# A change to a kernel

A Trainium2 kernel in raw Bass. Each change is traced through the code before it is run; then its result is given, and at the end why.

## The inputs

From the reference program:

~~~python
kernel_name = 'mk_adaln_d2_jaxref_r8_89b478'
~~~

The reference program's inputs, by name, type and shape:

~~~text
L0_attn_hidden_states: float32 [16, 256, 128]
L0_attn_Wq: float32 [128, 128]
L0_attn_bq: float32 [128]
L0_attn_Wk: float32 [128, 128]
L0_attn_bk: float32 [128]
L0_attn_Wv: float32 [128, 128]
L0_attn_bv: float32 [128]
L0_attn_Wo: float32 [128, 128]
L0_attn_bo: float32 [128]
L0_ffn_Wqkv: float32 [6, 128, 3072]
L0_ffn_q_scale: float32 [6, 64]
L0_ffn_k_scale: float32 [6, 64]
L0_ffn_Wo: float32 [6, 1024, 128]
L0_ffn_ln_g: float32 [6, 128]
L0_ffn_ln_b: float32 [6, 128]
L0_ffn_W1: float32 [6, 128, 682]
L0_ffn_b1: float32 [6, 682]
L0_ffn_W2: float32 [6, 341, 128]
L0_ffn_b2: float32 [6, 128]
L0_c: float32 [16, 128]
L0_wmod: float32 [128, 768]
L1_attn_in_proj_w: float32 [128, 512]
L1_attn_conv_w: float32 [256, 1, 4]
L1_attn_conv_b: float32 [256]
L1_attn_x_proj_w: float32 [256, 96]
L1_attn_dt_proj_w: float32 [64, 256]
L1_attn_dt_proj_b: float32 [256]
L1_attn_A_log: float32 [256, 16]
L1_attn_D_param: float32 [256]
L1_attn_out_proj_w: float32 [256, 128]
L1_ffn_W: float32 [128, 128]
L1_ffn_b: float32 [128]
L1_ffn_lora_down: float32 [4, 100]
L1_ffn_lora_up: float32 [50, 4]
L1_ffn_down_aux: float32 [100, 128]
L1_ffn_up_aux: float32 [128, 50]
L1_c: float32 [16, 128]
L1_wmod: float32 [128, 768]
~~~

## The kernel

This version passes the check below. Parts that the changes do not touch are left out, as marked.

~~~python
from contextlib import ExitStack
import numpy as np
import concourse.bass as bass
from concourse import mybir
F32 = mybir.dt.float32
BF16 = mybir.dt.bfloat16
F32R = mybir.dt.float32r
ALU = mybir.AluOpType
ACT = mybir.ActivationFunctionType
AX = mybir.AxisListType
P = 128
NB, NT = 16, 256
TT = NT // P
H0, D0 = 16, 8
HB, DB = 16, 64
INNER = HB * DB
WIN = 32
# ... lines 18 to 20 left out
NS, CH, RANK, TAPS = 16, 256, 64, 4
# ... lines 22 to 25 left out
KEYS = P + WIN
MASKED = -1e30
def wait(engine, semaphore, value):
    if isinstance(value, int) and value <= 0:
        return
    engine.wait_ge(semaphore, value)
# ... lines 32 to 34 left out
    def sb(self, name, shape, dtype=F32):
        return self.stack.enter_context(self.nc.sbuf_tensor(f"{self.stage}_{name}", shape, dtype))
    def sems(self, names):
        return [self.stack.enter_context(self.nc.semaphore(f"{self.stage}_{name}")) for name in names.split()]
# ... lines 39 to 75 left out
        for half in range(2):
# ... lines 77 to 177 left out
    def __init__(self, s, name, xn=None):
# ... lines 179 to 182 left out
        self.xn = s.sb(name + "_xn", [P, TT, P]) if xn is None else xn
        self.moment, self.var_ready, self.rstd_ready, self.normed = s.sems(
            " ".join(f"{name}_{x}" for x in ("moment", "var_ready", "rstd_ready", "normed")))
def layernorm_stats(nc, dve, ln, src, n):
    for tt in range(TT):
        last = nc.vector.bn_stats(ln.st[:, tt], src[:, tt])
# ... lines 189 to 191 left out
    for tt in range(TT):
        last = nc.vector.bn_aggr(ln.mv[:, tt], ln.st[:, tt])
# ... lines 194 to 196 left out
def layernorm_pool(nc, pool, ln, g, n):
    pool.wait_ge(ln.var_ready, n + 1)
    nc.gpsimd.tensor_tensor(ln.rstd[:], ln.var[:], g.neg_half[:, 0:TT], ALU.pow).then_inc(ln.rstd_ready, 1)
def layernorm_apply(nc, dve, ln, src, n):
    dve.wait_ge(ln.rstd_ready, n + 1)
    for tt in range(TT):
        last = nc.vector.tensor_scalar(ln.xn[:, tt], src[:, tt], ln.mv[:, tt, 0:1], ln.rstd[:, tt:tt + 1], ALU.subtract, ALU.mult)
# ... lines 204 to 208 left out
QM_PIECES = 4
class StepA:
    def __init__(self, n, odd, front, heads, tail, last):
        self.n, self.odd, self.front, self.heads, self.tail, self.last = n, odd, front, heads, tail, last
# ... lines 213 to 222 left out
def phase_a(nc, g, d, ps):
    with ExitStack() as stack:
# ... lines 225 to 230 left out
        s.Pr = s.sb("Pr", [P, 4, TT, NT]); s.PT = s.sb("PT", [P, 4, TT, NT])
# ... lines 232 to 236 left out
        s.s_done, s.max_done, s.exp_done, s.t_done, s.pt_act, s.pt_dve, s.pv_done, s.rinv_ready = s.sems(
            "s_done max_done exp_done t_done pt_act pt_dve pv_done rinv_ready")
# ... lines 239 to 242 left out
        S_BANK, T_BANK, O_BANK, FRONT_BANK, TAIL_BANK = (0, 1), (2, 3), (4, 5), 6, 7
# ... lines 244 to 266 left out
        def _(dve):
            def body(step):
                n, f, t, u = step.n, step.n + 1, step.n - 1, step.n - 2
                pf = 1 - step.odd
# ... lines 271 to 326 left out
        def _(pool):
            def body(step):
                n, f, t = step.n, step.n + 1, step.n - 1
                pf = 1 - step.odd
                if step.front:
                    layernorm_pool(nc, pool, s.l1, g, f)
                    heads = H0 // QM_PIECES
# ... lines 334 to 345 left out
        def _(act):
            def body(step):
                n, f, t, u = step.n, step.n + 1, step.n - 1, step.n - 2
                pf = 1 - step.odd
# ... lines 350 to 384 left out
        def _(pe):
            def body(step):
                n, f, t, u = step.n, step.n + 1, step.n - 1, step.n - 2
                pf, pa = 1 - step.odd, step.odd
                for slot in range(SLOTS):
# ... lines 390 to 447 left out
                    if k is not None:
                        wait_pt(pe, item, k)
                        if k == 0:
                            pe.wait_ge(s.v_ready, item + 1)
                            wait(pe, s.o_ready, item - 1)
# ... lines 453 to 459 left out
                        last.then_inc(s.pv_done, 1)
            phase_a_steps(pe, body)
ITEMS = DEPTH * NB
WCHUNKS = 6
RAW = 3
# ... lines 465 to 489 stand in the diff
        if attn and slot in LATE_SLOT:
            uses.append(("tr", LATE_SLOT[slot]))
        if front and slot in TRANSPOSE_SLOT:
# ... lines 493 to 496 left out
class Step:
    def __init__(self, n, odd, front, tail, ffn, half=None, convert=False):
        self.n, self.odd, self.front, self.tail, self.ffn, self.convert = n, odd, front, tail, ffn, convert
# ... lines 500 to 504 left out
        else:
            self.attn = True
            self.uses = self.uses_before = spare_uses(True, True, True, True)
            start = sum(len(spare_uses(*stages_of(i))) for i in range(-1, 2))
            self.halves, self.first = every * half, start + (every if odd else 0) - 2 * every
    def spare(self, use):
        i = self.first + self.uses.index(use)
        return i % 2, self.halves + i // 2
    def spare_of_before(self, use):
        i = self.first - len(self.uses_before) + self.uses_before.index(use)
        return i % 2, self.halves + i // 2
def phase_b_steps(engine, body):
    def whole(n):
        stages = stages_of(n)
        items = [divmod(n + d, NB) if there else None for d, there in zip((1, 0, -1, -2), stages)]
        body(Step(n, n % 2, items[0], items[2], items[3], convert=n == -1))
    def inner(l):
        with engine.Fori(1, NB // 2 - 1) as pair:
            n, half = NB * l + 2 * pair + 1, NB // 2 * l + pair
# ... lines 524 to 527 left out
    with engine.Fori(0, DEPTH - 1) as l:
        inner(l)
        n, half = NB * l + NB - 1, NB // 2 * l + NB // 2 - 1
# ... lines 531 to 537 left out
def phase_b(nc, g, d, ps):
    with ExitStack() as stack:
        s = Store(nc, stack, "b")
        s.Wraw = s.sb("Wraw", [P, RAW, 512])
        s.Whi = s.sb("Whi", [P, 3 * INNER], F32R); s.Wlo = s.sb("Wlo", [P, 3 * INNER], F32R)
        s.Wo = s.sb("Wo", [P, INNER // P, P]); s.W1 = s.sb("W1", [P, 2 * FF]); s.W2 = s.sb("W2", [P, 3, P])
# ... lines 544 to 552 stand in the diff
        s.rrep = s.sb("rrep", [P, TT, 4, DB]); s.rb = s.sb("rb", [P, 2, NT]); s.oT = s.sb("oT", [P, HPAIRS, NT])
        s.lp = s.sb("lp", [P, 7]); s.lnp = s.sb("lnp", [P, 2])
        s.xs2 = s.sb("xs2", [P, NT]); s.xtok = s.sb("xtok", [P, TT, P]); s.xnT = s.sb("xnT", [P, NT])
        s.ha = s.sb("ha", [P, 3, NT]); s.hgate = s.sb("hgate", [P, 3, NT])
        s.ff = LayerNorm(s, "ff", s.xtok)
# ... lines 558 to 565 stand in the diff
        s.normed = s.sems("normed_0 normed_1")
        s.spare_full = s.sems("spare_full_0 spare_full_1")
        s.spare_free = s.sems("spare_free_0 spare_free_1")
        block = stack.enter_context(nc.Block())
        S_BANK, F_BANK, T_BANK, O_BANK, SPARE = (0, 1), (2, 3), 4, 5, (6, 7)
        OWN, BEFORE = slice(P + WIN, P + KEYS), slice(P, P + WIN)
        def pair_at(step, slot, lag):
            if (slot - lag) % 2:
                return None, None
            p = (slot - lag) // 2
# ... lines 576 to 587 stand in the diff
                for c in pieces:
                    wait(sp, s.w_ready, WCHUNKS * l + c + 1 - RAW)
                    sp.dma_start(s.Wraw[:, c % RAW], d["L0_ffn_Wqkv"][l, :, c * 512:(c + 1) * 512]).then_inc(s.wqkv_in[c % RAW], 16)
            for l in range(DEPTH):
                load_chunks(l, range(RAW if l == 0 else WCHUNKS))
                if l:
                    sp.wait_ge(s.shifted, NB * l)
                sp.dma_start(s.Wo[:], d["L0_ffn_Wo"][l].rearrange("(c p) n -> p c n", p=P)).then_inc(s.wo_in, 16)
# ... lines 596 to 610 left out
        def _(pe):
            def body(step):
                n, f, t, u = step.n, step.n + 1, step.n - 1, step.n - 2
                pf, pa = 1 - step.odd, step.odd
                def take_spare(use):
                    bank, uses = step.spare(use)
                    wait(pe, s.spare_free[bank], uses)
                    return ps[:, SPARE[bank]]
                def give_spare(use, last):
                    last.then_inc(s.spare_full[step.spare(use)[0]], 1)
                def read_out(bank_uses):
                    bank, uses = bank_uses
                    pe.wait_ge(s.spare_free[bank], uses + 1)
# ... lines 624 to 630 stand in the diff
                    give_spare(("tr", which), last)
                def values(slot):
                    item, p = pair_at(step, slot, PAIR_PV)
                    if p is None:
                        return
                    pe.wait_ge(s.pt_ready, HPAIRS * item + p + 1)
                    pe.wait_ge(s.before_ready, HPAIRS * item + p + 1)
                    if p == 0:
                        pe.wait_ge(s.act_front, len(PIECES) * (item + 1))
                    if p % 2 == 0:
                        wait(pe, s.onorm, GROUPS * item + p // 2)
# ... lines 642 to 662 stand in the diff
                        q, k = s.qkT[:, pa, p], s.qkT[:, pa, INNER // P + p]
                        for j in range(2):
                            side = slice(j * DB, (j + 1) * DB)
                            nc.tensor.matmul(ps[:, S_BANK[j], WIN:KEYS], q[side, 0:P], k[side, 0:P], start=False, stop=False, skip_group_check=True)
                        for j in range(2):
                            side = slice(j * DB, (j + 1) * DB)
# ... lines 669 to 674 stand in the diff
                        if slot == 0:
                            pe.wait_ge(s.xs_ready, f + 1)
                        if tt == 0:
                            pe.wait_ge(s.w_ready, WCHUNKS * step.front[0] + c + 1)
                        wait(pe, s.act_front, N * f + slot - 1)
                        if slot - 2 in QK:
                            pe.wait_ge(s.dve_uv, N_QK * f + QK.index(slot - 2) + 1)
                        rows, cols = slice(tt * P, (tt + 1) * P), slice(c * 512, (c + 1) * 512)
# ... lines 683 to 697 stand in the diff
                        pe.wait_ge(s.rrep_ready, GROUPS * item + i + 1)
                        for p in range(2):
                            for tt in range(TT):
                                last = nc.tensor.transpose(bank[:, p * NT + tt * P:p * NT + (tt + 1) * P],
                                                           s.rrep[:, tt, 2 * p:2 * p + 2].rearrange("p j e -> p (j e)"), g.ident[:])
# ... lines 703 to 715 stand in the diff
                            for tt in range(TT):
                                last = nc.tensor.transpose(bank[:, tt * P:(tt + 1) * P], s.xs2[:, tt * P:(tt + 1) * P], g.ident[:])
                            give_spare(("xt", 0), last)
                        if slot == XN_SLOT:
                            bank = take_spare(("xn", 0))
                            pe.wait_ge(s.ff.normed, t + 1)
# ... lines 722 to 724 left out
                    if step.ffn is not None:
# ... lines 726 to 737 left out
                        if slot == W2_SLOT:
                            bank = take_spare(("w2", 0))
                            pe.wait_ge(s.w2_in, 32 * lu + 32)
                            pe.wait_ge(s.hg_ready, u + 1)
# ... lines 742 to 748 stand in the diff
                        transpose_qk(f, TRANSPOSE_SLOT[slot])
            phase_b_steps(pe, body)
        @block.scalar
        def _(act):
            act.wait_ge(s.zeroed, 1)
            def body(step):
                n, f, t, u = step.n, step.n + 1, step.n - 1, step.n - 2
                pf, pa = 1 - step.odd, step.odd
                def full_spare(use):
                    bank, uses = step.spare(use)
                    act.wait_ge(s.spare_full[bank], uses + 1)
                    return bank
                def store_qk(parity, which):
                    tt, four = which
# ... lines 763 to 765 left out
                def exps(slot):
                    if not step.attn or slot % 2:
                        return
                    p = slot // 2
                    act.wait_ge(s.max_done, HPAIRS * n + p + 1)
                    wait(act, s.t_done, HPAIRS * n + p - 1)
                    wait(act, s.before_ready, HPAIRS * n + p - 1)
                    for j in range(2):
                        h = 2 * p + j
                        nc.scalar.activation(s.Pr[:, p % 2, j, 0:P], ps[:, S_BANK[j], WIN:KEYS], ACT.Exp,
                                             bias=s.nm[:, h, 0:1], accum_out=s.ssum[:, h, 0:1])
                        last = nc.scalar.activation(s.Pr[:, p % 2, j, P:], ps[:, S_BANK[j], KEYS:2 * KEYS], ACT.Exp,
                                                    bias=s.nm[:, h, 1:2], accum_out=s.ssum[:, h, 1:2])
                    last.then_inc(s.exp_done, 1)
                for slot in range(SLOTS):
                    if step.convert:
                        for c in ((0, 1) if slot == 0 else (slot + 1,) if slot < WCHUNKS - 1 else ()):
                            act.wait_ge(s.wqkv_in[c % RAW], 16 * (WCHUNKS // RAW) * step.front[0] + 16 * (c // RAW) + 16)
# ... lines 784 to 789 stand in the diff
                        if c < 4:
                            i = QK.index(slot)
                            wait(act, s.dve_red, N_QK * f + i - 1)
                            nc.scalar.activation(s.sq[:, i % 2], ps[:, F_BANK[slot % 2]], ACT.Square).then_inc(s.act_front, 1)
# ... lines 794 to 811 stand in the diff
                        nc.scalar.activation(s.rb[:], ps[:, SPARE[bank]].rearrange("p (a t) -> p a t", a=2), ACT.Copy).then_inc(s.spare_free[bank], 1)
                    if step.tail is not None:
                        if slot == XN_SLOT:
                            bank = full_spare(("xn", 0))
                            act.wait_ge(s.lnp_ready, t + 1)
                            nc.scalar.activation(s.xnT[:], ps[:, SPARE[bank], 0:NT], ACT.Identity, bias=s.lnp[:, 1:2],
                                                 scale=s.lnp[:, 0:1]).then_inc(s.spare_free[bank], 1)
                    if step.ffn is not None:
                        if slot in W1_SLOT:
# ... lines 821 to 825 left out
                            nc.scalar.activation(s.ha[0:width, c], ps[0:width, SPARE[bank], 0:NT], ACT.Identity,
                                                 bias=s.lp[0:width, 1 + c:2 + c]).then_inc(s.spare_free[bank], 1)
                        if slot == GELU_SLOT:
                            for c in range(3):
                                b, uses = step.spare(("w1", c))
                                act.wait_ge(s.spare_free[b], uses + 1)
# ... lines 832 to 834 left out
                    if step.front is not None and slot in TRANSPOSE_SLOT:
                        if slot == min(TRANSPOSE_SLOT):
                            wait(act, s.s_done, HPAIRS * (f - 1))
                        store_qk(pf, TRANSPOSE_SLOT[slot])
            phase_b_steps(act, body)
        @block.vector
# ... lines 841 to 847 stand in the diff
            dve.sem_inc(s.x_ready, NB)
            lower, upper = slice(0, P // 2), slice(P // 2, P)
            def split_input(item, parity, src):
                dve.wait_ge(s.x_ready, item + 1)
                wait(dve, s.proj_done, len(PIECES) * (item - 1))
                own, shifted = g.xT[lower, bass.ds(src, NT)], g.xT[upper, bass.ds(src, NT - 1)]
                nc.vector.tensor_scalar_mul(s.xhi[lower, parity], own, 1.0)
                nc.vector.tensor_scalar_mul(s.xhi[upper, parity, 1:NT], shifted, 1.0).then_inc(s.xhi_done, 1)
                dve.wait_ge(s.xhi_done, item + 1)
                nc.vector.tensor_tensor(s.xlo[lower, parity], own, s.xhi[lower, parity].bitcast(F32), ALU.subtract)
                nc.vector.tensor_tensor(s.xlo[upper, parity, 1:NT], shifted, s.xhi[upper, parity, 1:NT].bitcast(F32), ALU.subtract).then_inc(s.xs_ready, 1)
            def body(step):
                n, f, t, u = step.n, step.n + 1, step.n - 1, step.n - 2
                def full_spare(use):
                    bank, uses = step.spare(use)
                    dve.wait_ge(s.spare_full[bank], uses + 1)
                    return bank
# ... lines 865 to 869 left out
                if step.tail is not None:
                    lt, dst = known(step.tail[0]), known(step.tail[1] * NT)
                    x_lower, x_upper, x_all = g.xT[lower, bass.ds(dst, NT)], g.xT[upper, bass.ds(dst, NT - 1)], g.xT[:, bass.ds(dst, NT)]
                if step.ffn is not None:
# ... lines 874 to 929 stand in the diff
                        sin = g.rotab[:, bass.ds(lf, 1), 2 * which + 1, tt]
                        nc.vector.tensor_tensor(s.w[:, tt, c * 512:(c + 1) * 512].rearrange("p (h e) -> p h e", e=DB),
                                                ps[:, F_BANK[slot % 2]].rearrange("p (h e) -> p h e", e=DB),
                                                g.rotab[:, bass.ds(lf, 1), 2 * which, tt].broadcast_to((P, 8, DB)), ALU.mult)
                        for z in range(2):
                            last = nc.vector.tensor_tensor(turned[:, :, z], raw[:, :, 1 - z],
                                                           sin[:, :, z * (DB // 2):(z + 1) * (DB // 2)].broadcast_to((P, 8, DB // 2)), ALU.mult)
# ... lines 937 to 952 stand in the diff
                            dve.wait_ge(s.spare_free[bank], step.spare(("xt", 0))[1] + 1)
                            layernorm_stats(nc, dve, s.ff, s.xtok, t)
# ... lines 955 to 967 stand in the diff
                        bank = full_spare(("w2", 0))
                        nc.vector.scalar_tensor_tensor(out=x_end, in0=ps[:, SPARE[bank], 0:NT], scalar=s.lp[:, 0:1], in1=x_end,
                                                       op0=ALU.add, op1=ALU.add).then_inc(s.spare_free[bank], 1)
                        dve.wait_ge(s.spare_free[bank], step.spare(("w2", 0))[1] + 1)
# ... lines 972 to 975 left out
        def _(pool):
            def body(step):
                f, t, u = step.n + 1, step.n - 1, step.n - 2
                for slot in range(SLOTS):
                    if step.front is not None and slot in QK:
                        tt, c = PIECES[slot]
                        i = QK.index(slot)
# ... lines 983 to 1004 stand in the diff
SCAN_SLOT = {5: 0, 9: 1}
C_SLOT = {8 + i: i for i in range(PAIRS)}
# ... lines 1007 to 1018 left out
        self.n, self.odd, self.inner, self.delta, self.states, self.tail, self.store = n, odd, inner, delta, states, tail, store
# ... lines 1020 to 1029 left out
def phase_c(nc, g, d, ps, out):
    with ExitStack() as stack:
# ... lines 1032 to 1049 left out
        s.zb_ready, s.abs_done, s.exp_done, s.sp_done, s.delta_ready, s.du_ready, s.dA_ready, s.b_full, s.c_full = s.sems(
            "zb_ready abs_done exp_done sp_done delta_ready du_ready dA_ready b_full c_full")
# ... lines 1052 to 1057 left out
        B_BANK, C_BANK, Y_BANK, F_BANK, G_BANK, TAIL_BANK = (0, 1), (2, 3), 4, 5, 6, 7
# ... lines 1059 to 1084 left out
        def _(dve):
# ... lines 1086 to 1093 left out
            def body(step):
# ... lines 1095 to 1105 left out
                for slot in range(SLOTS):
# ... lines 1107 to 1139 left out
                    if step.states and slot in SCAN_SLOT:
                        half = SCAN_SLOT[slot]
# ... lines 1142 to 1176 left out
        def _(pool):
            def body(step):
# ... lines 1179 to 1182 left out
                for slot in range(SLOTS):
# ... lines 1184 to 1186 left out
                    if step.states:
                        for j, is_c, i in copies(slot):
                            rows = s.rows[:, j % 2]
# ... lines 1190 to 1204 left out
        def _(act):
            act.wait_ge(s.zeroed, 1)
            act.sem_inc(s.stored, 16)
            def body(step):
# ... lines 1209 to 1212 left out
                for slot in range(SLOTS):
# ... lines 1214 to 1248 left out
                    if step.delta and slot in FACTOR_SLOT:
                        if slot == min(FACTOR_SLOT):
                            act.wait_ge(s.delta_ready, f + 1)
                        for j in range(*FACTOR_SLOT[slot]):
                            half, c, i = j // NS, j % NS // (NS // 2), j // NS * (NS // 2) + j % (NS // 2)
# ... lines 1254 to 1375 left out
        g.ident = g.sb("ident", [P, P]); g.neg_half = g.sb("neg_half", [P, 2 * HB])
# ... lines 1377 to 1380 left out
        ps = stack.enter_context(nc.psum_tensor("ps", [P, 8, 512], F32))
# ... lines 1382 to 1398 left out
    half = np.arange(0, DB, 2, dtype=np.float32)
# ... lines 1400 to 1427 left out
~~~

## The check

Each version is built for the chip and then run in the instruction-level simulator with its race detector on. The run must end, and the outputs must be finite and agree with the reference within bounds. A version can fail by a data race, a semaphore race, a deadlock, NaN or inf, wrong values, a read of memory that it has not written, or a refusal by the build. The simulator fills memory that was never written with NaN and refuses most reads of bytes that still belong to an earlier tile.

## Change 1, to the kernel above

~~~diff
--- before.py
+++ after.py
@@ -465,25 +465,24 @@
 PIECES = [(0, 0), (0, 1), (0, 2), (0, 3), (1, 0), (1, 1), (1, 2), (1, 3), (0, 4), (0, 5), (1, 4), (1, 5)]
 QK = [slot for slot, (_, c) in enumerate(PIECES) if c < 4]
 N_QK = len(QK)
-POWER_SLOT = {3: 0, 7: 1}
-POOL_NORM_SLOT, NORM_SLOT = {10: 1}, {7: 0}
-TRANSPOSE_SLOT = {8: (0, 0), 10: (0, 2), 11: (0, 1), 12: (0, 3), 13: (1, 0), 14: (1, 2)}
-LATE_SLOT = {1: (1, 1), 2: (1, 3)}
 HPAIRS = HB // 2
-PAIR_T, PAIR_PV, GROUP_O = 2, 3, 6
 GROUPS = HPAIRS // 2
-WO_SLOT, RES_SLOT, XT_SLOT, STATS_SLOT, NORMED_SLOT, XN_SLOT = 4, 5, 10, 11, 14, 15
-W1_SLOT = {3: 0, 5: 1, 7: 2}
-GELU_SLOT, GATE_SLOT, W2_SLOT, END_SLOT, SPLIT_SLOT = 8, 9, 15, 15, 12
+PAIR_T, PAIR_PV = 2, 4
+SPREAD_SLOT, TURN_SLOT, SCALE_SLOT = 4, 5, 7
+DVE_NORM_SLOT, POOL_NORM_SLOT = {5: 0, 7: 1}, 10
+TRANSPOSE_SLOT = {9: (0, 0), 10: (0, 2), 11: (0, 1), 13: (1, 0), 14: (1, 2)}
+LATE_SLOT = {1: (0, 3), 3: (1, 1), 6: (1, 3)}
+WO_SLOT, RES_SLOT, XT_SLOT, STATS_SLOT, NORMED_SLOT, XN_SLOT = (4, 5), 6, 8, 9, 11, 12
+W1_SLOT = {2: 0, 3: 1, 7: 2}
+GELU_SLOT, GATE_SLOT, W2_SLOT, END_SLOT, SPLIT_SLOT = 9, 11, 15, 15, 12
 def spare_uses(front, attn, tail, ffn):
     uses = []
     for slot in range(SLOTS):
-        if tail and slot == 0:
-            uses.append(("rb", GROUPS - 1))
-        if attn and slot and slot % 4 == 0:
-            uses.append(("rb", slot // 4 - 1))
+        group = (slot - TURN_SLOT) // 4
+        if slot % 4 == TURN_SLOT % 4 and (attn if group >= 0 else tail):
+            uses.append(("rb", group % GROUPS))
         if tail:
-            uses += [(kind, 0) for at, kind in ((WO_SLOT, "wo"), (XT_SLOT, "xt"), (XN_SLOT, "xn")) if slot == at]
+            uses += [(kind, 0) for at, kind in ((WO_SLOT[0], "wo"), (XT_SLOT, "xt"), (XN_SLOT, "xn")) if slot == at]
         if ffn:
             uses += [("w1", W1_SLOT[slot])] if slot in W1_SLOT else []
             uses += [("w2", 0)] if slot == W2_SLOT else []
@@ -544,9 +543,9 @@
         s.xhi = s.sb("xhi", [P, 2, NT], F32R); s.xlo = s.sb("xlo", [P, 2, NT], F32R)
         s.w = s.sb("w", [P, TT, 2 * INNER])
         s.vt = s.sb("vt", [P, 4, 512]); s.sq = s.sb("sq", [P, 2, 512])
-        s.ss = s.sb("ss", [P, TT, 2 * HB]); s.ssm = s.sb("ssm", [P, TT, 2 * HB]); s.rn = s.sb("rn", [P, TT, 2 * HB])
+        s.ss = s.sb("ss", [P, TT, 2 * HB]); s.rn = s.sb("rn", [P, TT, 2 * HB])
         s.qkT = s.sb("qkT", [P, 2, 2 * INNER // P, NT])
-        s.V = s.sb("V", [P, 2, TT, HPAIRS, 3 * DB])
+        s.V = s.sb("V", [P, 2, TT, INNER])
         s.nm = s.sb("nm", [P, HB, TT]); s.ssum = s.sb("ssum", [P, HB, TT]); s.rinv = s.sb("rinv", [P, HB, TT])
         s.Pr = s.sb("Pr", [P, 2, 2, P + KEYS])
         s.PT = s.sb("PT", [P, 2, 2, 2 * KEYS])
@@ -558,8 +557,8 @@
         s.zeroed, s.wo_in, s.w1_in, s.w2_in, s.whi_done, s.w_ready = s.sems("zeroed wo_in w1_in w2_in whi_done w_ready")
         s.xhi_done, s.xs_ready, s.proj_done, s.act_front, s.dve_uv, s.dve_red, s.pool_add = s.sems(
             "xhi_done xs_ready proj_done act_front dve_uv dve_red pool_add")
-        s.clamp_done, s.pool_r, s.s_done, s.max_done, s.exp_done, s.t_done, s.pt_ready, s.before_ready = s.sems(
-            "clamp_done pool_r s_done max_done exp_done t_done pt_ready before_ready")
+        s.pool_r, s.s_done, s.max_done, s.exp_done, s.t_done, s.pt_ready, s.before_ready = s.sems(
+            "pool_r s_done max_done exp_done t_done pt_ready before_ready")
         s.pv_done, s.rinv_ready, s.rrep_ready, s.onorm, s.lp_ready, s.lnp_ready, s.shifted, s.gelu_done, s.hg_ready, s.x_ready = s.sems(
             "pv_done rinv_ready rrep_ready onorm lp_ready lnp_ready shifted gelu_done hg_ready x_ready")
         s.wqkv_in = s.sems(" ".join(f"wqkv_in_{i}" for i in range(RAW)))
@@ -576,12 +575,13 @@
             if p >= 0:
                 return (step.n, p) if step.attn else (None, None)
             return (step.n - 1, p + HPAIRS) if step.tail is not None else (None, None)
-        def group_at(step, slot):
-            if slot % 4:
+        def group_at(step, slot, lag):
+            if (slot - lag) % 4:
                 return None, None
-            if slot:
-                return (step.n, slot // 4 - 1) if step.attn else (None, None)
-            return (step.n - 1, GROUPS - 1) if step.tail is not None else (None, None)
+            i = (slot - lag) // 4
+            if i >= 0:
+                return (step.n, i) if step.attn else (None, None)
+            return (step.n - 1, i + GROUPS) if step.tail is not None else (None, None)
         @block.sync
         def _(sp):
             def load_chunks(l, pieces):
@@ -624,7 +624,7 @@
                 def transpose_qk(item, which):
                     tt, four = which
                     bank = take_spare(("tr", which))
-                    pe.wait_ge(s.normed[tt], item + 1)
+                    pe.wait_ge(s.normed[tt], 2 * item + four // 2 + 1)
                     for i in range(4):
                         c = four * 4 + i
                         last = nc.tensor.transpose(bank[:, i * P:(i + 1) * P], s.w[:, tt, c * P:(c + 1) * P], g.ident[:])
@@ -642,21 +642,24 @@
                     pt, v = s.PT[:, p % 2], s.V[:, pa if slot >= PAIR_PV else 1 - pa]
                     at = p % 2 * NT
                     for j in range(2):
-                        side = slice(j * DB, j * DB + P)
-                        nc.tensor.matmul(ps[:, O_BANK, at:at + KEYS], v[:, 0, p, side], pt[:, j, 0:KEYS], start=j == 0, stop=False,
+                        side, head = slice(j * DB, (j + 1) * DB), slice((2 * p + j) * DB, (2 * p + j + 1) * DB)
+                        nc.tensor.matmul(ps[side, O_BANK, at:at + KEYS], v[:, 0, head], pt[:, j, 0:KEYS], start=True, stop=False,
                                          skip_group_check=True)
-                        last = nc.tensor.matmul(ps[:, O_BANK, at + P:at + NT], v[:, 1, p, side], pt[:, j, KEYS:KEYS + P], start=False, stop=j == 1,
+                    for j in range(2):
+                        side, head = slice(j * DB, (j + 1) * DB), slice((2 * p + j) * DB, (2 * p + j + 1) * DB)
+                        last = nc.tensor.matmul(ps[side, O_BANK, at + P:at + NT], v[:, 1, head], pt[:, j, KEYS:KEYS + P], start=False, stop=True,
                                                 skip_group_check=True)
                     last.then_inc(s.pv_done, 1)
                 for slot in range(SLOTS):
                     if step.attn and slot % 2 == 0:
                         p = slot // 2
                         if p == 0:
-                            read_out(step.spare_of_before(("tr", (1, 0))))
-                            read_out(step.spare_of_before(("tr", (1, 2))))
+                            for use in ((0, 0), (0, 2), (1, 0), (1, 2)):
+                                read_out(step.spare_of_before(("tr", use)))
                         if p == HPAIRS // 2:
-                            read_out(step.spare(("tr", (1, 1))))
-                            read_out(step.spare(("tr", (1, 3))))
+                            read_out(step.spare_of_before(("tr", (0, 1))))
+                            for use in LATE_SLOT.values():
+                                read_out(step.spare(("tr", use)))
                         wait(pe, s.exp_done, HPAIRS * n + p)
                         for j in range(2):
                             nc.tensor.matmul(ps[:, S_BANK[j], 0:TT * KEYS], g.ident_bf[:], g.mask_bf[:], start=True, stop=False, skip_group_check=True)
@@ -669,6 +672,15 @@
                             last = nc.tensor.matmul(ps[:, S_BANK[j], KEYS:2 * KEYS], q[side, P:NT], k[side, P - WIN:NT], start=False, stop=True,
                                                     skip_group_check=True)
                         last.then_inc(s.s_done, 1)
+                    values(slot)
+                    item, p = pair_at(step, slot, PAIR_T)
+                    if p is not None:
+                        pe.wait_ge(s.exp_done, HPAIRS * item + p + 1)
+                        wait(pe, s.pt_ready, HPAIRS * item + p)
+                        for j in range(2):
+                            nc.tensor.transpose(ps[:, T_BANK, j * NT:j * NT + P], s.Pr[:, p % 2, j, 0:P], g.ident[:])
+                            last = nc.tensor.transpose(ps[:, T_BANK, j * NT + P:(j + 1) * NT], s.Pr[:, p % 2, j, OWN], g.ident[:])
+                        last.then_inc(s.t_done, 1)
                     if step.front is not None and slot < len(PIECES):
                         tt, c = PIECES[slot]
                         N = len(PIECES)
@@ -683,15 +695,7 @@
                         nc.tensor.matmul(ps[:, F_BANK[slot % 2]], s.xlo[:, pf, rows], s.Whi[:, cols], start=True, stop=False)
                         nc.tensor.matmul(ps[:, F_BANK[slot % 2]], s.xhi[:, pf, rows], s.Wlo[:, cols], start=False, stop=False)
                         nc.tensor.matmul(ps[:, F_BANK[slot % 2]], s.xhi[:, pf, rows], s.Whi[:, cols], start=False, stop=True).then_inc(s.proj_done, 1)
-                    item, p = pair_at(step, slot, PAIR_T)
-                    if p is not None:
-                        pe.wait_ge(s.exp_done, HPAIRS * item + p + 1)
-                        wait(pe, s.pt_ready, HPAIRS * item + p)
-                        for j in range(2):
-                            nc.tensor.transpose(ps[:, T_BANK, j * NT:j * NT + P], s.Pr[:, p % 2, j, 0:P], g.ident[:])
-                            last = nc.tensor.transpose(ps[:, T_BANK, j * NT + P:(j + 1) * NT], s.Pr[:, p % 2, j, OWN], g.ident[:])
-                        last.then_inc(s.t_done, 1)
-                    item, i = group_at(step, slot)
+                    item, i = group_at(step, slot, TURN_SLOT)
                     if i is not None:
                         use = ("rb", i)
                         bank = take_spare(use)
@@ -703,13 +707,16 @@
                         give_spare(use, last)
                     if step.tail is not None:
                         lt = step.tail[0]
-                        if slot == WO_SLOT:
-                            bank = take_spare(("wo", 0))
-                            pe.wait_ge(s.onorm, GROUPS * (t + 1))
-                            pe.wait_ge(s.wo_in, 16 * lt + 16)
-                            for c in range(INNER // P):
-                                last = nc.tensor.matmul(bank[:, 0:NT], s.Wo[:, c], s.oT[:, c], start=c == 0, stop=c == INNER // P - 1)
-                            give_spare(("wo", 0), last)
+                        if slot in WO_SLOT:
+                            half = WO_SLOT.index(slot)
+                            if half == 0:
+                                bank_wo = take_spare(("wo", 0))
+                                pe.wait_ge(s.wo_in, 16 * lt + 16)
+                            pe.wait_ge(s.onorm, GROUPS * t + 2 * half + 2)
+                            for c in range(half * 4, half * 4 + 4):
+                                last = nc.tensor.matmul(bank_wo[:, 0:NT], s.Wo[:, c], s.oT[:, c], start=c == 0, stop=c == INNER // P - 1)
+                            if half == 1:
+                                give_spare(("wo", 0), last)
                         if slot == XT_SLOT:
                             bank = take_spare(("xt", 0))
                             pe.wait_ge(s.shifted, t + 1)
@@ -742,7 +749,6 @@
                             for c, (_, width) in enumerate(FF_CHUNKS):
                                 last = nc.tensor.matmul(bank[:, 0:NT], s.W2[0:width, c], s.ha[0:width, c], start=c == 0, stop=c == 2)
                             give_spare(("w2", 0), last)
-                    values(slot)
                     if step.attn and slot in LATE_SLOT:
                         transpose_qk(n, LATE_SLOT[slot])
                     if step.front is not None and slot in TRANSPOSE_SLOT:
@@ -784,6 +790,13 @@
                             if c == 0:
                                 wait(act, s.proj_done, len(PIECES) * f)
                             nc.scalar.activation(s.Whi[:, c * 512:(c + 1) * 512], s.Wraw[:, c % RAW], ACT.Copy).then_inc(s.whi_done, 1)
+                    item, p = pair_at(step, slot, PAIR_T)
+                    if p is not None:
+                        act.wait_ge(s.t_done, HPAIRS * item + p + 1)
+                        wait(act, s.pv_done, HPAIRS * item + p - 1)
+                        nc.scalar.activation(s.PT[:, p % 2].rearrange("p j (k c) -> p j k c", k=TT)[:, :, :, 0:P],
+                                             ps[:, T_BANK].rearrange("p (j k c) -> p j k c", j=2, k=TT), ACT.Copy).then_inc(s.pt_ready, 1)
+                    exps(slot)
                     if step.front is not None and slot < len(PIECES):
                         tt, c = PIECES[slot]
                         act.wait_ge(s.proj_done, len(PIECES) * f + slot + 1)
@@ -794,18 +807,9 @@
                         else:
                             if (tt, c) == (0, 4):
                                 wait(act, s.pv_done, HPAIRS * (f - 1))
-                            pairs = slice((c - 4) * 4, (c - 3) * 4)
-                            nc.scalar.activation(s.V[:, pf, tt, pairs].rearrange("p a (r e) -> p a r e", e=DB)[:, :, 0:3:2],
-                                                 ps[:, F_BANK[slot % 2]].rearrange("p (a r e) -> p a r e", r=2, e=DB),
+                            nc.scalar.activation(s.V[:, pf, tt, (c - 4) * 512:(c - 3) * 512], ps[:, F_BANK[slot % 2]],
                                                  ACT.Copy).then_inc(s.act_front, 1)
-                    item, p = pair_at(step, slot, PAIR_T)
-                    if p is not None:
-                        act.wait_ge(s.t_done, HPAIRS * item + p + 1)
-                        wait(act, s.pv_done, HPAIRS * item + p - 1)
-                        nc.scalar.activation(s.PT[:, p % 2].rearrange("p j (k c) -> p j k c", k=TT)[:, :, :, 0:P],
-                                             ps[:, T_BANK].rearrange("p (j k c) -> p j k c", j=2, k=TT), ACT.Copy).then_inc(s.pt_ready, 1)
-                    exps(slot)
-                    item, i = group_at(step, slot)
+                    item, i = group_at(step, slot, TURN_SLOT)
                     if i is not None:
                         bank = full_spare(("rb", i))
                         wait(act, s.onorm, GROUPS * item + i)
@@ -841,7 +845,7 @@
         def _(dve):
             for buffer in (s.xhi, s.xlo):
                 nc.vector.memset(buffer[:].bitcast(F32), 0.0)
-            for buffer in (s.xs2, s.ha, s.V, s.PT):
+            for buffer in (s.xs2, s.ha, s.PT):
                 nc.vector.memset(buffer[:], 0.0)
             nc.vector.memset(s.hgate[:], 0.0).then_inc(s.zeroed, 1)
             dve.wait_ge(s.zeroed, 1)
@@ -874,56 +878,69 @@
                     lu, end = known(step.ffn[0]), known(step.ffn[1] * NT)
                     x_end = g.xT[:, bass.ds(end, NT)]
                     nc.vector.tensor_scalar_mul(s.lp[:], g.lparam[:, bass.ds(lu, 1), 2:9].rearrange("p a k -> p (a k)"), 1.0).then_inc(s.lp_ready, 1)
-                def divide(slot):
-                    if step.attn and slot % 4 == 3:
-                        i = slot // 4
-                        heads = slice(4 * i, 4 * i + 4)
-                        dve.wait_ge(s.exp_done, HPAIRS * n + 2 * i + 2)
-                        nc.vector.reciprocal(s.rinv[:, heads], s.ssum[:, heads]).then_inc(s.rinv_ready, 1)
-                        if i:
-                            b, uses = step.spare(("rb", i - 1))
-                            dve.wait_ge(s.spare_full[b], uses + 1)
-                        elif step.tail is not None:
-                            b, uses = step.spare(("rb", GROUPS - 1))
-                            dve.wait_ge(s.spare_full[b], uses + 1)
-                        dve.wait_ge(s.rinv_ready, GROUPS * n + i + 1)
-                        nc.vector.tensor_copy(s.rrep[:], s.rinv[:, heads].rearrange("p h (t o) -> p t h o", o=1).broadcast_to((P, TT, 4, DB))).then_inc(s.rrep_ready, 1)
-                    if slot % 4 == GROUP_O % 4:
-                        i = (slot - GROUP_O) // 4
-                        item, i = (n, i) if i >= 0 else (n - 1, i + GROUPS)
-                        if step.attn if item is n else step.tail is not None:
-                            dve.wait_ge(s.pv_done, HPAIRS * item + 2 * i + 2)
-                            if i == 0 and step.tail is not None:
-                                full_spare(("wo", 0))
-                            b, uses = step.spare(("rb", i))
-                            dve.wait_ge(s.spare_free[b], uses + 1)
-                            nc.vector.tensor_tensor(s.oT[:, 2 * i:2 * i + 2], ps[:, O_BANK].rearrange("p (a t) -> p a t", a=2), s.rb[:],
-                                                    ALU.mult).then_inc(s.onorm, 1)
+                def spread_sums(slot):
+                    item, i = group_at(step, slot, SPREAD_SLOT)
+                    if i is None:
+                        return
+                    heads = slice(4 * i, 4 * i + 4)
+                    dve.wait_ge(s.exp_done, HPAIRS * item + 2 * i + 2)
+                    nc.vector.reciprocal(s.rinv[:, heads], s.ssum[:, heads]).then_inc(s.rinv_ready, 1)
+                    if slot >= TURN_SLOT:
+                        b, uses = step.spare(("rb", i - 1))
+                        dve.wait_ge(s.spare_full[b], uses + 1)
+                    elif slot == SPREAD_SLOT and step.tail is not None:
+                        b, uses = step.spare(("rb", GROUPS - 1))
+                        dve.wait_ge(s.spare_full[b], uses + 1)
+                    elif slot < SPREAD_SLOT:
+                        b, uses = step.spare_of_before(("rb", i - 1))
+                        dve.wait_ge(s.spare_full[b], uses + 1)
+                    dve.wait_ge(s.rinv_ready, GROUPS * item + i + 1)
+                    wide = s.rinv[:, heads].rearrange("p h (t o) -> p t h o", o=1).broadcast_to((P, TT, 4, DB))
+                    nc.vector.tensor_tensor(s.rrep[:], wide, wide, ALU.max).then_inc(s.rrep_ready, 1)
+                def scale_outputs(slot):
+                    item, i = group_at(step, slot, SCALE_SLOT)
+                    if i is None:
+                        return
+                    dve.wait_ge(s.pv_done, HPAIRS * item + 2 * i + 2)
+                    if i == 0 and step.tail is not None:
+                        full_spare(("wo", 0))
+                    b, uses = step.spare(("rb", i))
+                    dve.wait_ge(s.spare_free[b], uses + 1)
+                    nc.vector.tensor_tensor(s.oT[:, 2 * i:2 * i + 2], ps[:, O_BANK].rearrange("p (a t) -> p a t", a=2), s.rb[:],
+                                            ALU.mult).then_inc(s.onorm, 1)
                 for slot in range(SLOTS):
                     if step.convert:
                         for c in ((0, 1) if slot == 0 else (slot + 1,) if slot < WCHUNKS - 1 else ()):
                             cols = slice(c * 512, (c + 1) * 512)
                             dve.wait_ge(s.whi_done, WCHUNKS * lf + c + 1)
                             nc.vector.tensor_tensor(s.Wlo[:, cols], s.Wraw[:, c % RAW], s.Whi[:, cols].bitcast(F32), ALU.subtract).then_inc(s.w_ready, 1)
-                    divide(slot)
+                    scale_outputs(slot)
+                    item, p = pair_at(step, slot, PAIR_T)
+                    if p is not None:
+                        dve.wait_ge(s.exp_done, HPAIRS * item + p + 1)
+                        wait(dve, s.pv_done, HPAIRS * item + p - 1)
+                        nc.vector.transpose(s.PT[P - WIN:P, p % 2, :, P:KEYS], s.Pr[0:WIN, p % 2, :, BEFORE]).then_inc(s.before_ready, 1)
                     if step.attn and slot % 2 == 0:
                         p = slot // 2
                         dve.wait_ge(s.s_done, HPAIRS * n + p + 1)
                         nc.vector.tensor_reduce(s.nm[:, 2 * p:2 * p + 2], ps[:, S_BANK[0]:S_BANK[1] + 1, 0:TT * KEYS].rearrange("p j (t k) -> p j t k", t=TT),
                                                 AX.X, ALU.max, negate=True).then_inc(s.max_done, 1)
-                    item, p = pair_at(step, slot, PAIR_T)
-                    if p is not None:
-                        dve.wait_ge(s.exp_done, HPAIRS * item + p + 1)
-                        wait(dve, s.pv_done, HPAIRS * item + p - 1)
-                        nc.vector.transpose(s.PT[P - WIN:P, p % 2, :, P:KEYS], s.Pr[0:WIN, p % 2, :, BEFORE]).then_inc(s.before_ready, 1)
+                    spread_sums(slot)
                     if step.front is not None and slot in QK:
                         tt, c = PIECES[slot]
                         which, i = c // 2, QK.index(slot)
                         dve.wait_ge(s.act_front, len(PIECES) * f + slot + 1)
-                        if step.attn and c == 0:
-                            for use in ((0, 1), (0, 3)) if tt == 0 else ((1, 1), (1, 3)):
-                                b, uses = step.spare_of_before(("tr", use)) if tt == 0 else step.spare(("tr", use))
+                        if step.attn and (tt, c) == (0, 0):
+                            for use in ((0, 0), (0, 2), (0, 1)):
+                                b, uses = step.spare_of_before(("tr", use))
                                 dve.wait_ge(s.spare_full[b], uses + 1)
+                        if step.attn and (tt, c) == (1, 0):
+                            for use in ((1, 0), (1, 2)):
+                                b, uses = step.spare_of_before(("tr", use))
+                                dve.wait_ge(s.spare_full[b], uses + 1)
+                        if step.attn and (tt, c) in ((0, 3), (1, 1), (1, 3)):
+                            b, uses = step.spare(("tr", (tt, c)))
+                            dve.wait_ge(s.spare_full[b], uses + 1)
                         wait(dve, s.pool_add, N_QK * f + i - 3)
                         raw = ps[:, F_BANK[slot % 2]].rearrange("p (h z e) -> p h z e", z=2, e=DB // 2)
                         turned = s.vt[:, i % 4].rearrange("p (h z e) -> p h z e", z=2, e=DB // 2)
@@ -937,16 +954,13 @@
                         last.then_inc(s.dve_uv, 1)
                         nc.vector.tensor_reduce(s.ss[:, tt, c * 8:(c + 1) * 8], s.sq[:, i % 2].rearrange("p (h e) -> p h e", e=DB),
                                                 AX.X, ALU.add).then_inc(s.dve_red, 1)
-                        if c == 3:
-                            dve.wait_ge(s.dve_red, N_QK * f + i + 1)
-                            nc.vector.tensor_scalar_max(s.ssm[:, tt], s.ss[:, tt], 1e-24).then_inc(s.clamp_done, 1)
                     if step.tail is not None:
                         if slot == RES_SLOT:
                             bank = full_spare(("wo", 0))
+                            nc.vector.tensor_tensor(s.xs2[lower], ps[lower, SPARE[bank], 0:NT], x_lower, ALU.add)
+                            nc.vector.tensor_tensor(s.xs2[upper, 1:NT], ps[upper, SPARE[bank], 0:NT - 1], x_upper, ALU.add).then_inc(s.shifted, 1)
                             nc.vector.tensor_tensor(x_all, ps[:, SPARE[bank], 0:NT], x_all, ALU.add).then_inc(s.spare_free[bank], 1)
                             dve.wait_ge(s.spare_free[bank], step.spare(("wo", 0))[1] + 1)
-                            nc.vector.tensor_scalar_mul(s.xs2[lower], x_lower, 1.0)
-                            nc.vector.tensor_scalar_mul(s.xs2[upper, 1:NT], x_upper, 1.0).then_inc(s.shifted, 1)
                         if slot == STATS_SLOT:
                             bank = full_spare(("xt", 0))
                             nc.vector.tensor_copy(s.xtok[:], ps[:, SPARE[bank], 0:NT].rearrange("p (t e) -> p t e", t=TT)).then_inc(s.spare_free[bank], 1)
@@ -955,13 +969,13 @@
                         if slot == NORMED_SLOT:
                             layernorm_apply(nc, dve, s.ff, s.xtok, t)
                             nc.vector.tensor_scalar_mul(s.lnp[:], g.lparam[:, bass.ds(lt, 1), 0:2].rearrange("p a k -> p (a k)"), 1.0).then_inc(s.lnp_ready, 1)
-                    if step.front is not None and slot in NORM_SLOT:
-                        tt = NORM_SLOT[slot]
-                        dve.wait_ge(s.pool_r, TT * f + tt + 1)
-                        dve.wait_ge(s.pool_add, N_QK * f + 4 * tt + 4)
-                        rows = s.w[:, tt].rearrange("p (h e) -> p h e", e=DB)
-                        nc.vector.tensor_tensor(rows, rows, s.rn[:, tt].rearrange("p (h o) -> p h o", o=1).broadcast_to((P, 2 * HB, DB)),
-                                                ALU.mult).then_inc(s.normed[tt], 1)
+                    if step.front is not None and slot in DVE_NORM_SLOT:
+                        half = DVE_NORM_SLOT[slot]
+                        heads = slice(half * HB, (half + 1) * HB)
+                        dve.wait_ge(s.pool_r, N_QK * f + 2 * half + 2)
+                        rows = s.w[:, 0, half * INNER:(half + 1) * INNER].rearrange("p (h e) -> p h e", e=DB)
+                        nc.vector.tensor_tensor(rows, rows, s.rn[:, 0, heads].rearrange("p (h o) -> p h o", o=1).broadcast_to((P, HB, DB)),
+                                                ALU.mult).then_inc(s.normed[0], 1)
                     if step.front is not None and slot == SPLIT_SLOT:
                         split_input(f + 1, step.odd, next_src)
                     if step.ffn is not None and slot == END_SLOT:
@@ -983,22 +997,21 @@
                         pool.wait_ge(s.dve_uv, N_QK * f + i + 1)
                         rows = s.w[:, tt, c * 512:(c + 1) * 512]
                         nc.gpsimd.tensor_tensor(rows, rows, s.vt[:, i % 4], ALU.add).then_inc(s.pool_add, 1)
-                    if step.front is not None and slot in POWER_SLOT:
-                        tt = POWER_SLOT[slot]
-                        pool.wait_ge(s.clamp_done, TT * f + tt + 1)
-                        nc.gpsimd.tensor_tensor(s.rn[:, tt], s.ssm[:, tt], g.neg_half[:], ALU.pow).then_inc(s.pool_r, 1)
-                    if step.front is not None and slot in POOL_NORM_SLOT:
-                        tt = POOL_NORM_SLOT[slot]
-                        pool.wait_ge(s.pool_r, TT * f + tt + 1)
-                        pool.wait_ge(s.pool_add, N_QK * f + 4 * tt + 4)
-                        rows = s.w[:, tt].rearrange("p (h e) -> p h e", e=DB)
-                        nc.gpsimd.tensor_tensor(rows, rows, s.rn[:, tt].rearrange("p (h o) -> p h o", o=1).broadcast_to((P, 2 * HB, DB)),
-                                                ALU.mult).then_inc(s.normed[tt], 1)
+                        heads = slice(c * 8, (c + 1) * 8)
+                        pool.wait_ge(s.dve_red, N_QK * f + i + 1)
+                        nc.gpsimd.tensor_tensor(s.rn[:, tt, heads], s.ss[:, tt, heads], g.neg_half[:, 0:8], ALU.pow).then_inc(s.pool_r, 1)
+                    if step.tail is not None and slot == STATS_SLOT:
+                        layernorm_pool(nc, pool, s.ff, g, t)
+                    if step.front is not None and slot == POOL_NORM_SLOT:
+                        for half in range(2):
+                            heads = slice(half * HB, (half + 1) * HB)
+                            pool.wait_ge(s.pool_r, N_QK * f + 4 + 2 * half + 2)
+                            rows = s.w[:, 1, half * INNER:(half + 1) * INNER].rearrange("p (h e) -> p h e", e=DB)
+                            nc.gpsimd.tensor_tensor(rows, rows, s.rn[:, 1, heads].rearrange("p (h o) -> p h o", o=1).broadcast_to((P, HB, DB)),
+                                                    ALU.mult).then_inc(s.normed[1], 1)
                     if step.ffn is not None and slot == GATE_SLOT:
                         pool.wait_ge(s.gelu_done, u + 1)
                         nc.gpsimd.tensor_tensor(s.ha[:], s.ha[:], s.hgate[:], ALU.mult).then_inc(s.hg_ready, 1)
-                    if step.tail is not None and slot == STATS_SLOT:
-                        layernorm_pool(nc, pool, s.ff, g, t)
             phase_b_steps(pool, body)
 PAIRS = NS // 2
 B_SLOT = {i: i for i in range(PAIRS)}
~~~

### Trace

1. Hunks in order.
 - Slot tables and `spare_uses`: rb at slots 1, 5, 9, 13; PAIR_PV 4; 5 front and 3 late transposes; wo over slots 4 and 5.
 - Buffers: `ssm` dropped, `V` becomes `[P, 2, TT, INNER]`. Semaphore `clamp_done` dropped. `group_at` takes a lag.
 - PE: `normed` counts doubled; PV matmuls write 64 partitions each; new `read_out` sets; values and T moved ahead of projection; wo halves.
 - ACT: PT copy and exps moved up; flat V copy.
 - DVE: V memset gone; `spread_sums` and `scale_outputs` replace `divide`; new waits before writing `w`; clamp gone; xs2 straight from PSUM; norm of tt 0 by halves.
 - Pool: pow per piece (`pool_r`), norm of tt 1 by halves, layernorm moved.

2. Does the spare order match? Steady uses by slot: 1 rb3, tr(0,3); 2 w1.0; 3 w1.1, tr(1,1); 4 wo; 5 rb0; 6 tr(1,3); 7 w1.2; 8 xt; 9 rb1, tr(0,0); 10 tr(0,2); 11 tr(0,1); 12 xn; 13 rb2, tr(1,0); 14 tr(1,2); 15 w2. That is 19. Two steps make 38, so 19 per bank, and `every * half` holds. Start is 5+11+15=31; for n=3, half=1, the index is 31+19-38+38=50 = 31+19. PE takes in the order rb, wo, xt, xn, w1, w2, late, front, which is the list order.

3. Does the split wo upset a bank? It is taken at slot 4 and given at the end of slot 5, with rb0 given between, but rb0 is the next index and hence the other bank. tr(1,3) at slot 6 takes wo's bank and waits for its free, given by DVE in RES_SLOT 6. DVE at slot 6 first needs `s_done` and the slot 6 projection, both ahead of the late transpose on PE. Only at slot 7 does DVE wait for tr(1,3). No cycle.

4. wo operands: half 0 needs `onorm >= 4t+2` for chunks 0..3 (groups 0 and 1), half 1 needs 4t+4. Group 3 of item n-1 is scaled at slot 3. Overwriting oT[0:2] at slot 7 waits for `full_spare(("wo", 0))`, so the reads of oT are over.

5. Groups by hand. Spread at slots 0 (i=3 of n-1), 4, 8, 12 waits for exp_done 8*item+2i+2, made at ACT slot 4i+2. rrep reuse: slot 0 waits for rb2 of the previous step, slot 4 for rb3 of this step, slot 8 for rb0, slot 12 for rb1. Each is the immediately preceding reader. PE turns at 4i+5; ACT writes `s.rb` after onorm 4*item+i; scale at 4i+7 waits for pv_done 2i+2, made at PE slot 4i+6. PV of the next even pair is at 4i+8 and waits for onorm i+1. At n=0 the tail is absent, so slots 0, 1 and 3 do nothing. At n=ITEMS only i=3 runs. DVE in0 and in1 of the max share the same start partition.

6. PSUM accumulation. Pair p has at=0 or 256. j=0 writes partitions 0-63, columns at..at+160, start=True; j=1 does the same on 64-127. The Trainium skill's PSUM page says that start clears the whole bank in the quadrants written, so could j=1 clear j=0? Its quadrants are 2 and 3, not 0 and 1. Then the no-start matmul adds at columns 128..159 and overwrites 160..255, whose bits were cleared. Pair p+1's start clears pair p's bits, but p is complete. The same page allows different column tiles in one bank. V heads (2p+j)*64 cover 0..1023 and the copies for c=4, 5 at both tt fill all of it, so the memset is not needed. The `act_front` wait at p==0 demands all 12 pieces.

7. PT and Pr buffers. T for q is at slot 2q+2, PV for q at 2q+4. The PT copy and the DVE block wait for pv_done 8*item+q-1, i.e. pair q-2, at PE slot 2q. exps for pair q+1 wait for t_done and before_ready up to q-1. PE at slot 2q+2: S for q+1, values for q-1, T for q; values needs pt_ready and before_ready from slot 2q. ACT then copies PT, runs exps, then the front piece; the projection waits for ACT and DVE of slot-2. No cycle.

8. V reuse: item n+1 overwrites the parity of n-1, whose last pair is at slot 2, and (0,4) waits for pv_done 8*(f-1).

9. qkT readiness. p=0 needs chunks 0 and 8: fours 0 and 2 of both tt, all read out from the previous step. p=4 needs fours 1 and 3: (0,1) from before, (0,3), (1,1), (1,3) from slots 1, 3, 6, all before slot 8. For n=0 the front-only step has all five.

10. `w` reuse by DVE. Slot 0 waits for (0,0), (0,2), (0,1); slot 3 for (0,3), issued at slot 1; slot 4 for (1,0) and (1,2); slot 5 for (1,1), slot 3; slot 7 for (1,3), slot 6. All eight are covered before their own write.

11. Norm counts. Index i gets pool_r 8f+i+1. DVE half 0 needs 2, half 1 needs 4; Pool halves need 6 and 8. Was the dropped `pool_add` wait needed? Each Pool core runs its add before its pow on the same partitions, and pool_r rises when all cores finish, so the add is in. `normed` reaches 2*item+1, then +2; four//2+1 selects them. `ss` reuse: DVE waits for pool_add 8f+i-3, an add queued behind the previous item's pow i. `rn[:, 0]` is rewritten only after dve_uv of the next item, behind the DVE norm.

12. Clamp gone: a zero sum would give inf. Sums over 64 squares of projections of real tokens are not zero; column 0 lacks only the shifted half. That closes on data.

13. Residual: xs2 lower and upper take ps + x before x_all is rewritten; columns 1..255 come from 0..254, the same values as before. `spare_free` rises only on the last PSUM reader. `shifted` now comes before x_all, but its printed waiters use xs2 or Wo. Column 0 of upper keeps its zero. xs2's former reader, xt, was awaited at STATS.

14. Layernorm: stats 9, pool 9, apply 11, xn 12; Pool then does norm 10 and gate 11 after gelu 9, and w2 is at 15. The W1 wait on xnT lies in left-out lines and carries no verdict.

15. Forecast: nothing found breaks. The riskiest new access is the pair of start=True matmuls into one O bank, closed by their disjoint quadrants; next is the early rewriting of `w`, closed by the per-use spare_full waits. A pass is expected.

Verdict before the run: it passes the check (chance of passing: 84 in 100).

### Result

The version failed with a data race.

~~~text
RaceCondition: Single-core race (core 0)
WRITE(all_xT) without proper synchronization with prior op READ(all_xT) which is DVE instruction #1062, but this WRITE is only synchronized with DVE instructions through #1057.
Prior Instruction I-11613 : DVE TensorTensor wait:S[b_spare_full_1]>=10 out=[dt.float32@b_xs2_set:[[256, 64], [1, 256]]] in=[dt.float32@ps_set+3584:[[4096, 64], [1, 256]], dt.float32@all_xT_set:[[4096, 64], [1, 256]]] op=AluOpType.add 
Current Instruction I-11615 : DVE TensorTensor out=[dt.float32@all_xT_set:[[4096, 128], [1, 256]]] in=[dt.float32@ps_set+3584:[[4096, 128], [1, 256]], dt.float32@all_xT_set:[[4096, 128], [1, 256]]] op=AluOpType.add  update:S[b_spare_free_1]++1
~~~

## Trying a fix

The message names two DVE instructions: I-11613, #1062, adds `ps` and `all_xT` into the lower 64 partitions of `xs2`; I-11615 then writes all 128 partitions of `all_xT`, but is synchronized with DVE only through #1057. These are the first and third lines under `RES_SLOT`. Change 1 moved the `xs2` lines ahead of the in-place `x_all` add and made them read its old value. The former wait on `spare_free` still stands after `x_all`, so nothing separates the reads from the write. Queue order on DVE does not count as synchronization. Step 13 checked the order and the values, not completion. The upper `xs2` read has the same exposure. A repair must make `x_all` wait until both reads finish; `shifted`, raised by the second, already counts them as `t + 1`.

~~~diff
--- before.py
+++ after.py
@@ -960,4 +960,5 @@
                             nc.vector.tensor_tensor(s.xs2[lower], ps[lower, SPARE[bank], 0:NT], x_lower, ALU.add)
                             nc.vector.tensor_tensor(s.xs2[upper, 1:NT], ps[upper, SPARE[bank], 0:NT - 1], x_upper, ALU.add).then_inc(s.shifted, 1)
+                            dve.wait_ge(s.shifted, t + 1)
                             nc.vector.tensor_tensor(x_all, ps[:, SPARE[bank], 0:NT], x_all, ALU.add).then_inc(s.spare_free[bank], 1)
                             dve.wait_ge(s.spare_free[bank], step.spare(("wo", 0))[1] + 1)
~~~

The wait covers the upper `xs2` add and, as `split_input` already relies on with `xhi_done`, the lower one queued before it. `shifted` rises once per tail item, so `t + 1` is the count that PE also uses. Its producer stands ahead of the wait in the same queue and needs nothing from `x_all`, so no deadlock arises. The remaining risk is a second fault among the many moved accesses, hidden until now. Chance of passing: 82 in 100.

The patched version passed the check.

The run confirms that the added wait closes the race and that no other fault shows in this check; the patched version was not run on a chip. The patch cures the fault: `x_all` is now written only after both `xs2` adds have finished. It takes back no line of the change. One correction to the attempt above: the two instructions that the message names are the second and fourth lines under `RES_SLOT`, since the `bank` line stands first.

## Why change 1 failed

The deciding rule comes from the message: issue order on DVE does not count as order, so a wait or an explicit drain must cover the earlier read. Before the change the write came first, and the wait on `s.spare_free[bank]` stood between it and the two reads.

On a chip this pair looks harmless, not run. In the Trainium skill's VectorE model, an instruction is held until all earlier Vector instructions finish when an input's start quadrant differs from the last read of that memory. The upper add starts at partition 64, quadrant 2; the `x_all` add starts at quadrant 0. It is therefore held, and the wait only makes explicit an order that this model already gives.

The trace in hindsight. Step 13 went wrong. It stated that the `xs2` halves "take ps + x before x_all is rewritten" and used that issue order as completion order. It compared values and looked at other engines' waiters on `shifted`, but did not ask which wait stands between the reads and the write on DVE itself. The pass that step 15 forecast rested on step 13 and fell with it.

The diff showed the gap: the wait on `s.spare_free[bank]`, kept from the old order, ends up behind all three instructions. `split_input` shows the kernel's habit: it waits for `xhi_done` before its own dependent subtract.

Step 12 closed the removed clamp on an assumption about the input data, not on a line. The patched version passed without the clamp, so the assumption holds for the inputs checked; an input whose 64 squares sum to zero remains unguarded.

To carry over. When a change puts a write behind reads of the same bytes on DVE, find the semaphore wait or explicit drain between the last read and the write that covers the reads. This checker demands one or the other even where the Vector engine's hold rule would keep the chip in order.
